# A change to a kernel

A Trainium2 kernel in raw Bass. Each change is traced through the code before it is run; then its result is given, and at the end why.

## The inputs

From the reference program:

~~~python
kernel_name = 'mk_decoder_preln_d2_seqx_r8_7bdd04'
~~~

The reference program's inputs, by name, type and shape:

~~~text
x: float32 [2, 512, 128]
ctx_1024: float32 [2, 154, 128]
L0_attn_w_qkv: float32 [3072, 128]
L0_attn_w_out: float32 [128, 1024]
L0_xattn_Wq: float32 [128, 128]
L0_xattn_bq: float32 [128]
L0_xattn_Wk: float32 [128, 128]
L0_xattn_bk: float32 [128]
L0_xattn_Wv: float32 [128, 128]
L0_xattn_bv: float32 [128]
L0_xattn_Wo: float32 [128, 128]
L0_xattn_bo: float32 [128]
L0_ffn_w_gate: float32 [352, 128]
L0_ffn_w_up: float32 [352, 128]
L0_ffn_w_down: float32 [128, 352]
L1_attn_Wq: float32 [6, 128, 128]
L1_attn_bq: float32 [6, 128]
L1_attn_Wk: float32 [6, 128, 128]
L1_attn_bk: float32 [6, 128]
L1_attn_Wv: float32 [6, 128, 128]
L1_attn_bv: float32 [6, 128]
L1_attn_Wo: float32 [6, 128, 128]
L1_attn_bo: float32 [6, 128]
L1_attn_omega: float32 [6, 8, 8]
L1_attn_g1: float32 [6, 128]
L1_attn_be1: float32 [6, 128]
L1_attn_W1: float32 [6, 128, 512]
L1_attn_bf1: float32 [6, 512]
L1_attn_W2: float32 [6, 512, 128]
L1_attn_bf2: float32 [6, 128]
L1_attn_g2: float32 [6, 128]
L1_attn_be2: float32 [6, 128]
L1_xattn_Wq: float32 [128, 128]
L1_xattn_bq: float32 [128]
L1_xattn_Wk: float32 [128, 128]
L1_xattn_bk: float32 [128]
L1_xattn_Wv: float32 [128, 128]
L1_xattn_bv: float32 [128]
L1_xattn_Wo: float32 [128, 128]
L1_xattn_bo: float32 [128]
L1_ffn_Wqkv: float32 [6, 128, 3072]
L1_ffn_q_scale: float32 [6, 64]
L1_ffn_k_scale: float32 [6, 64]
L1_ffn_Wo: float32 [6, 1024, 128]
L1_ffn_ln_g: float32 [6, 128]
L1_ffn_ln_b: float32 [6, 128]
L1_ffn_W1: float32 [6, 128, 682]
L1_ffn_b1: float32 [6, 682]
L1_ffn_W2: float32 [6, 341, 128]
L1_ffn_b2: float32 [6, 128]
~~~

## The kernel

This version passes the check below. Parts that the changes do not touch are left out, as marked.

~~~python
import math
from contextlib import ExitStack
import concourse.bass as bass
from concourse import mybir
F32 = mybir.dt.float32
BF16 = mybir.dt.bfloat16
I32 = mybir.dt.int32
ALU = mybir.AluOpType
ACT = mybir.ActivationFunctionType
AX = mybir.AxisListType.X
B, T, C = 2, 512, 128
N = B * T
NT = T // 128
S = 154
SH = S // 2
H, D = 16, 64
NP = H // 2
WIN = 32
INNER = H * D
# ... lines 20 to 25 left out
LAYERS = 6
DI = int(128 * 4 * 2 / 3)
DIC = [(0, 128), (128, 128), (256, DI - 256)]
NEG = -1e30
class Signal:
    def __init__(self, book, name, sem):
        self.book = book.setdefault(name, {})
        self.sem, self.name, self.n = sem, name, 0
        self.seen = set()
    def mark(self, key=None):
        self.n += 1
        if key is not None:
            assert key not in self.seen, key
            self.seen.add(key)
            self.book[key] = self.n
        return self.sem, 1
    def at(self, key):
        return self.sem, self.book.get(key, 1)
def build(nc, A, out, book):
    nc.disable_value_cache = True
    with ExitStack() as c:
# ... lines 47 to 50 left out
        def raw(name):
            return c.enter_context(nc.semaphore(name))
        ps = c.enter_context(nc.psum_tensor("ps", [128, 8, 512], F32))
        x = sb("x", [128, N])
        mean_m = sb("mean_m", [128, 128])
        ident = sb("ident", [128, 128])
        identb = sb("identb", [128, 128], BF16)
        band = sb("band", [128, 2, 384], BF16)
        bandw = sb("bandw", [128, 384], BF16)
        eps5 = sb("eps5", [128, 11])
        xc = sb("xc", [128, B, T])
# ... lines 62 to 74 left out
                    return v.rearrange("p (a b) -> p a b", a=dims[0])
                if len(dims) == 3:
                    return v.rearrange("p (a b c) -> p a b c", a=dims[0], b=dims[1])
                return v
        full = [sg(f"full{k}") for k in range(8)]
        free = [sg(f"free{k}") for k in range(8)]
# ... lines 81 to 86 stand in the diff
            for k in banks:
                t = taken[k]
                if t.n > 0:
                    pe.wait_ge(free[k].sem, t.n)
                t.mark()
        def step(eng, sgn, ins):
            ins.then_inc(*sgn.mark(("step", sgn.n)))
            eng.wait_ge(*sgn.at(("step", sgn.n - 1)))
        def read(eng, bank, sgn, key):
            eng.wait_ge(*sgn.at(key))
            eng.sem_inc(free[bank].mark()[0], 1)
        def norm_mean_pe(pe, key, b, bank, src, wait=()):
            for w in wait:
                pe.wait_ge(*w)
            take(pe, bank)
            pe.matmul(ps[:, bank, :], mean_m[:, :], src, start=True, stop=True).then_inc(*full[bank].mark((key, b, "mean")))
        def norm_var_pe(pe, key, b, bank):
            pe.wait_ge(*squared.at((key, b)))
            take(pe, bank)
            pe.matmul(ps[:, bank, :], mean_m[:, :], sq[:, b, :], start=True, stop=True).then_inc(*full[bank].mark((key, b, "var")))
        def norm_pe(pe, key, b, bank, src, wait=()):
            norm_mean_pe(pe, key, b, bank, src, wait)
            norm_var_pe(pe, key, b, bank)
        def norm_sub_dve(dve, key, b, bank, src):
            dve.wait_ge(*full[bank].at((key, b, "mean")))
            dve.tensor_tensor(xc[:, b, :], src, ps[:, bank, :], ALU.subtract).then_inc(*centred.mark((key, b)))
            dve.wait_ge(*centred.at((key, b)))
        def norm_mul_dve(dve, key, b, out_=None):
            dve.wait_ge(*rooted.at((key, b)))
            dve.tensor_tensor(xn[:, b, :] if out_ is None else out_, xc[:, b, :], rs[:, b, :], ALU.mult).then_inc(*normed.mark((key, b)))
        def norm_dve(dve, key, b, bank, src, out_=None):
            norm_sub_dve(dve, key, b, bank, src)
            norm_mul_dve(dve, key, b, out_)
        def norm_sq_act(act, key, b, bank):
            act.wait_ge(*centred.at((key, b)))
            act.sem_inc(free[bank].mark()[0], 1)
            act.activation(sq[:, b, :], xc[:, b, :], ACT.Square).then_inc(*squared.mark((key, b)))
        def norm_root_act(act, key, b, bank, eps, scale=1.0):
            act.wait_ge(*full[bank].at((key, b, "var")))
            step(act, act_step, act.activation(rs[:, b, :], ps[:, bank, :], ACT.Ln, bias=eps5[:, eps:eps + 1], scale=scale))
            act.sem_inc(free[bank].mark()[0], 1)
            act.activation(rs[:, b, :], rs[:, b, :], ACT.Exp, scale=-0.5).then_inc(*rooted.mark((key, b)))
        def norm_act(act, key, b, bank, eps, scale=1.0):
            norm_sq_act(act, key, b, bank)
            norm_root_act(act, key, b, bank, eps, scale)
# ... lines 132 to 135 left out
        Wqkv = ar(3, INNER)
        Wo = ar(NP, C)
        V2 = ar(NT, INNER)
        tab0 = ar(4, T)
# ... lines 140 to 154 left out
        W1 = ar(2 * DI)
        W2 = ar(3, C)
        b1 = ar(6)
        lng = ar(3)
# ... lines 159 to 175 left out
        shifted = sg("shifted")
# ... lines 177 to 187 left out
        Y = 7
# ... lines 189 to 207 left out
        def a_q_pe(pe, key, b, p):
# ... lines 209 to 214 left out
            pe.matmul(ps[:, p % 2, :], Wqkv[:, 0, 128 * p:128 * p + 128], src_of(key, b), start=True, stop=True).then_inc(*full[p % 2].mark((key, b, "q", p)))
        def a_k_pe(pe, key, b, p):
# ... lines 217 to 221 left out
            pe.matmul(ps[:, kk, :], Wqkv[:, 1, 128 * p:128 * p + 128], src_of(key, b), start=True, stop=True).then_inc(*full[kk].mark((key, b, "k", p)))
# ... lines 223 to 398 left out
        def attn_pe(pe, units, l2, hooks, first=dict()):
            a_head_pe(pe, *units[0], l2, first)
            for n, (key, b) in enumerate(units):
                early, late = hooks(key, b)
                a_proj_pe(pe, key, b, l2, early)
                a_steps_pe(pe, key, b, l2, late)
                a_tail_pe(pe, key, b, l2, units[n + 1] if n + 1 < len(units) else None)
# ... lines 406 to 411 left out
        def a_square_act(act, key, b, p):
# ... lines 413 to 415 left out
            act.activation(squares(0, p), ps[:, p % 2, :], ACT.Square).then_inc(*q_sq.mark((key, b, p)))
            act.wait_ge(*full[2 + p % 2].at((key, b, "k", p)))
            act.activation(squares(1, p), ps[:, 2 + p % 2, :], ACT.Square).then_inc(*k_sq.mark((key, b, p)))
# ... lines 419 to 426 left out
        def a_proj_act(act, key, b, l2, hooks):
# ... lines 428 to 434 left out
            if l2:
# ... lines 436 to 438 left out
                act.activation(rn, ps[:, 5, :], ACT.Relu, bias=eps5[:, 6:7]).then_inc(*guarded.mark((key, b)))
                read(act, 5, guarded, (key, b))
                step(act, act_step, act.activation(rn, rn, ACT.Ln, scale=2.0 ** 20, bias=eps5[:, 7:8]))
                act.activation(rn, rn, ACT.Exp, scale=-0.5, bias=eps5[:, 3:4]).then_inc(*n_ready.mark((key, b)))
# ... lines 443 to 460 left out
        def a_exp_act(act, key, b, p, l2):
            for h in range(2):
                i = 2 * (p % 2) + h
                act.wait_ge(*subbed.at((key, b, p, h)))
                act.activation(blocks(P[:, i, :]), shft[:, i, :].rearrange("p (j k) -> p j k", j=4), ACT.Exp,
                               scale=8.0 if l2 else D ** -0.5).then_inc(*exped.mark((key, b, p, h)))
# ... lines 467 to 508 left out
        def attn_act(act, units, l2, hooks, first=dict()):
            a_head_act(act, *units[0], l2, first)
            for n, (key, b) in enumerate(units):
# ... lines 512 to 514 left out
                a_tail_act(act, key, b, l2, units[n + 1] if n + 1 < len(units) else None)
        def a_rope_dve(dve, key, b, p, l2):
            tb = tab if l2 else tab0
# ... lines 518 to 522 left out
            for w, (k, part, squared_) in enumerate(((p % 2, q_part, q_sq), (2 + p % 2, k_part, k_sq))):
# ... lines 524 to 527 left out
                dve.tensor_tensor(tmp[:, i, w, :], ps[:, k, :], tb[:, 2 * w, :], ALU.mult).then_inc(*part.mark((key, b, p, 0)))
                dve.tensor_tensor(sinp[:, i, T * w:T * w + T], ps[:, k, :], tb[:, 2 * w + 1, :], ALU.mult).then_inc(*part.mark((key, b, p, 1)))
                if p >= NP - 2:
                    read(dve, k, part, (key, b, p, 1))
        def a_proj_dve(dve, key, b, l2, hooks):
            for p in range(2, NP):
                a_rope_dve(dve, key, b, p, l2)
                if p in hooks:
                    hooks[p]()
        def a_q_norm_dve(dve, key, b, p):
            dve.wait_ge(*roped.at((key, b, p)))
            dve.wait_ge(*full[3].at((key, b, "spread", p)))
            dve.tensor_tensor(Q[:, p, :], Q[:, p, :], ps[:, 3, :], ALU.mult).then_inc(*q_norm.mark((key, b, p)))
            if p == NP - 1:
                read(dve, 3, q_norm, (key, b, p))
            if p < FIRST:
                dve.wait_ge(*k_added.at((key, b, p)))
                dve.wait_ge(*full[2].at((key, b, "spread", p)))
                dve.tensor_tensor(KT[:, p, :], KT[:, p, :], ps[:, 2, :], ALU.mult).then_inc(*k_first.mark((key, b, p)))
        def a_rest_dve(dve, key, b):
            dve.wait_ge(*high_out.at((key, b)))
            dve.scalar_tensor_tensor(rest, high, eps5[:, 8:9], rn, ALU.mult, ALU.add).then_inc(*rest_out.mark((key, b)))
        def a_parts_dve(dve, key, b):
            dve.wait_ge(*mid_out.at((key, b)))
            dve.wait_ge(*rest_out.at((key, b)))
            dve.scalar_tensor_tensor(three_parts, mid, eps5[:, 9:10], rest, ALU.mult, ALU.add).then_inc(*parts_out.mark((key, b)))
        def a_sum_dve(dve, key, b, p, l2):
            i, g = p % 3, 2 * (p % 2)
            if l2:
                dve.wait_ge(*exped.at((key, b, p, 1)))
                dve.tensor_reduce(nm[:, i, 8:16].rearrange("p (h j) -> p h j", h=2),
                                  P[:, g:g + 2, :].rearrange("p h (j k) -> p h j k", j=4)[:, :, :, 0:KW], AX, ALU.add).then_inc(*added.mark((key, b, p, 1)))
            else:
                for h in range(2):
                    dve.wait_ge(*exped.at((key, b, p, h)))
                    dve.tensor_reduce(nm[:, i, 8 + 4 * h:12 + 4 * h], blocks(P[:, g + h, :]), AX, ALU.add).then_inc(*added.mark((key, b, p, h)))
            dve.wait_ge(*added.at((key, b, p, 1)))
            dve.reciprocal(nm[:, i, 16:24], nm[:, i, 8:16]).then_inc(*inverted.mark((key, b, p)))
        def a_top_dve(dve, key, b, p):
# ... lines 567 to 569 left out
                dve.wait_ge(*full[h].at((key, b, "s", p)))
                dve.tensor_reduce(nm[:, i, 4 * h:4 * h + 4], s4(h), AX, ALU.max).then_inc(*topped.mark((key, b, p, h)))
            for h in range(2):
                dve.wait_ge(*topped.at((key, b, p, h)))
                dve.tensor_tensor(shft[:, 2 * (p % 2) + h, :].rearrange("p (j k) -> p j k", j=4), s4(h),
                                  nm[:, i, 4 * h:4 * h + 4].unsqueeze(2).to_broadcast([128, 4, KW]), ALU.subtract)\
                    .then_inc(*subbed.mark((key, b, p, h)))
# ... lines 577 to 583 stand in the diff
                    first[p]()
            for n, (key, b) in enumerate(units):
                early, late = hooks(key, b)
                a_proj_dve(dve, key, b, l2, early)
                if l2:
                    a_rest_dve(dve, key, b)
                    a_q_norm_dve(dve, key, b, 0)
                    a_parts_dve(dve, key, b)
                if "down" in early:
                    early["down"]()
                for p in range(NP):
                    a_top_dve(dve, key, b, p)
                    if l2 and p + 1 < NP:
                        a_q_norm_dve(dve, key, b, p + 1)
                    a_sum_dve(dve, key, b, p, l2)
                    if p in late:
                        late[p]()
# ... lines 601 to 606 stand in the diff
                read(dve, Y, x_new, (key, b))
                if NP + 2 in late:
                    late[NP + 2]()
        def a_k_raise_pool(pool, key, b, p):
            pool.wait_ge(*k_norm.at((key, b, p)))
            pool.wait_ge(*k_added.at((key, b, p)))
            pool.tensor_tensor(KT[:, p, :], KT[:, p, :], knr[:, p % 2, :], ALU.mult).then_inc(*k_raised.mark((key, b, p)))
        def attn_pool(pool, units, l2):
            for key, b in units:
                for p in range(NP):
                    i = slot(b, p)
                    swap_wait(pool, key, b, p)
                    pool.tensor_tensor(Q[:, p, :], tmp[:, i, 0, :], swp[:, i, 0:T], ALU.add).then_inc(*roped.mark((key, b, p)))
                    pool.tensor_tensor(KT[:, p, :], tmp[:, i, 1, :], swp[:, i, T:2 * T], ALU.add).then_inc(*k_added.mark((key, b, p)))
# ... lines 621 to 623 left out
                for p in range(NP):
                    pool.wait_ge(*inverted.at((key, b, p)))
                    for h in range(2):
                        v = blocks(P[:, 2 * (p % 2) + h, :])
                        pool.tensor_tensor(v, v, nm[:, p % 3, 16 + 4 * h:20 + 4 * h].unsqueeze(2).to_broadcast([128, 4, KW]), ALU.mult)\
# ... lines 629 to 635 left out
        def v2_sp(sp, key, b, i):
            hf, t = i // NT, i % NT
            cs = slice(512 * hf, 512 * hf + 512)
# ... lines 639 to 642 left out
        def attn_sp(sp, key, b, l2, loads=None):
# ... lines 644 to 654 left out
        moved, fwo_in, fw_in = raw("moved"), raw("fwo_in"), raw("fw_in")
        def wo_ready(pe, key):
            if key == "A":
                pe.wait_ge(third_in, 16 * THIRD)
            else:
                pe.wait_ge(fwo_in, 16 * (key[1] + 1))
        def src_ready(pe, key, b):
            if key == "A":
                pe.wait_ge(*normed.at(("A1", b)))
# ... lines 664 to 666 left out
        cols = lambda b: slice(T * b, T * b + T)
# ... lines 668 to 739 left out
        def e_q_pe(pe, b):
            pe.wait_ge(*normed.at(("E1", b)))
            take(pe, 2)
            pe.matmul(ps[:, 2, :], Ew[:, 0, :], xn[:, b, :], start=True, stop=True).then_inc(*full[2].mark(("E", b, "q")))
        def e_k_act(act, b):
            act.wait_ge(*full[1].at(("E", b, "kv")))
            act.activation(ktE[b], ps[:, 1, 0:S], ACT.Identity, bias=Eb[:, 1:2]).then_inc(*k_ready.mark(("E", b)))
        def e_q_act(act, b):
            act.wait_ge(*full[2].at(("E", b, "q")))
            act.activation(qtE[b], ps[:, 2, :], ACT.Identity, bias=Eb[:, 0:1]).then_inc(*q_ready.mark(("E", b)))
# ... lines 750 to 765 left out
        def out_dve(dve, key, b, bias, bank):
            dve.wait_ge(*full[bank].at((key, b, "y")))
            dve.scalar_tensor_tensor(x[:, cols(b)], ps[:, bank, :], bias, x[:, cols(b)], ALU.add, ALU.add)\
                .then_inc(*x_new.mark((key, b)))
            read(dve, bank, x_new, (key, b))
        B_SUM, B_DEN, B_Y = (2, 0), (3, 1), (4, 5)
        def b_qkv_pe(pe, b):
            pe.wait_ge(*normed.at(("B1", b)))
# ... lines 774 to 944 left out
        def w_scale_dve(dve):
            dve.wait_ge(third_in, 16 * THIRD)
            step(dve, dve_step, fp4_scale(dve, Cw, 70, wb))
        def w_spread_dve(dve):
            step(dve, dve_step, dve.tensor_tensor(Wv(), Cw, wide(wb[:, 1, :], 70), ALU.mult))
# ... lines 950 to 1028 left out
        def c_silu_act(act, b, half):
            k0, e_ = (4, 0)[half], eg[:, 2 * half:2 * half + 2, :]
            gate = ps[:, 4:6, 0:I0] if half == 0 else ps[:, 0:2, 0:I0]
# ... lines 1032 to 1068 left out
        def c_h_dve(dve, b):
            for half in range(2):
# ... lines 1071 to 1073 left out
                gate, up = (ps[:, 4:6, 0:I0], ps[:, 6:8, 0:I0]) if half == 0 else (ps[:, 0:2, 0:I0], ps[:, 2:4, 0:I0])
# ... lines 1075 to 1343 left out
        affine, relued = sg("affine"), sg("relued")
# ... lines 1345 to 1487 left out
        def d_down_pe(pe, l, c_, nxt, parts=range(4)):
# ... lines 1489 to 1705 left out
        def d_state_dve(dve, l, b):
            dve.wait_ge(*full[7].at(("D", l, b, "st")))
            dve.tensor_tensor(st[:, 3 * b:3 * b + 3, :].rearrange("p c (g d) -> p (c g) d", g=2), ps[:, 7, 0:384].rearrange("p (c d) -> p c d", d=64),
                              own.unsqueeze(1).to_broadcast([128, 6, 64]), ALU.mult).then_inc(*own_only.mark((l, b)))
            dve.wait_ge(*own_only.at((l, b)))
            dve.sem_inc(state.mark((l, b, 0))[0], 1)
            for ch in range(1, 3):
                dve.tensor_tensor(st[:, 3 * b + ch, :], st[:, 3 * b + ch - 1, :], st[:, 3 * b + ch, :], ALU.add).then_inc(*state.mark((l, b, ch)))
                dve.wait_ge(*state.at((l, b, ch)))
        def d_mask_dve(dve, l, b, ch):
# ... lines 1716 to 1719 left out
            for r in range(4):
                dve.wait_ge(*full[r].at(("D", l, b, ch, r)))
                dve.tensor_tensor(sT[:, ch % 2, r, :].rearrange("p (g i) -> p g i", g=4), ps[:, r, :].rearrange("p (g i) -> p g i", g=4),
                                  tri.unsqueeze(1).to_broadcast([128, 4, 128]), ALU.mult).then_inc(*masked.mark((l, b, ch, r)))
        def d_a_dve(dve, l, c_):
            dve.wait_ge(*full[6].at(("D", l, c_, "num", NT - 1)))
            dve.wait_ge(*d_inverted.at((l, c_)))
            dve.tensor_tensor(num_a[:, c_, :], ps[:, 6, :], recd[:, c_, :], ALU.mult).then_inc(*d_norm.mark((l, c_)))
        def d_centre_dve(dve, key, l, c_, bank, done, w):
            dve.wait_ge(*full[bank].at(("D", l, c_, done)))
            dve.tensor_scalar(xc[:, c_, :], ps[:, bank, :], Dbc[:, l % 2, w:w + 1], None, ALU.add).then_inc(*centred.mark((key, l, c_)))
# ... lines 1731 to 1738 left out
        def d_bias_dve(dve, l):
            dve.wait_ge(*full[5].at(("D", "bias", l)))
# ... lines 1741 to 1745 left out
        def d_om_dve(dve, l):
            if l > 0:
                dve.wait_ge(*full[phi_bank[0][1]].at(("D", l - 1, 1, "phi", 0, 1)))
            dve.tensor_tensor(Om.rearrange("p (a d) -> p a d", d=DS), OmS.rearrange("p (a d) -> p a d", d=DS),
                              omr.unsqueeze(1).to_broadcast([128, 2 * HS, DS]), ALU.mult).then_inc(*om_ready.mark(l))
        def d_scale_norm_dve(dve, key, l, c_):
            dve.wait_ge(*rooted.at((key, l, c_)))
            dve.tensor_tensor(xn[:, c_, :], xc[:, c_, :], rs[:, c_, :], ALU.mult).then_inc(*normed.mark((key, l, c_)))
        def d_sum_x_dve(dve, b):
            o_wait(dve, LAYERS, b)
            dve.tensor_tensor(x[:, cols(b)], x[:, cols(b)], o[:, cols(b)], ALU.add).then_inc(*x_new.mark(("D", b)))
# ... lines 1757 to 1791 left out
        def d_pool(pool):
            for h in range(HALVES):
                l, b = head_of(h)
                for g in range(2):
                    pool.wait_ge(*phi.at((l, b, 0, g)))
                    pool.tensor_tensor(Qf[:, b, g, :], Qz[:, b, 2 * g, :], Qz[:, b, 2 * g + 1, :], ALU.add).then_inc(*q_full.mark((l, b, g)))
# ... lines 1798 to 1834 left out
        def d_sp(sp):
            sp.wait_ge(*x_new.at(("A", 1)))
            for n in range(B * NT):
                sp.dma_start(Vz[:, n, :], A["zero"]).then_inc(d_zero, 16)
            sp.wait_ge(*x_new.at(("B", 1)))
            qkv_weights(sp, 0)
            sp.dma_start(OmS, A["OmS"]).then_inc(d_const, 16)
            sp.dma_start(Bn, A["Bn"]).then_inc(d_const, 16)
            sp.dma_start(own, A["own"]).then_inc(d_const, 16)
            sp.dma_start(centre_m, A["centre_m"]).then_inc(d_const, 16)
            ff_weights_d(sp, 0)
            ff_weights_d(sp, 1)
            for l in range(LAYERS - 1):
# ... lines 1848 to 1853 left out
        gg, f_mul = sg("gg"), sg("f_mul")
        f_const, scl_in, ff_in_ = raw("f_const"), raw("scl_in"), raw("ff_in_")
        tab_made, tab_first = sg("tab_made"), sg("tab_first")
        F_FF = 5 * 16
        xsh = sb("xsh", [128, B, T])
        aside = fix[:, 2112:2112 + N].rearrange("p (b t) -> p b t", b=B)
        fsq, frs, fxn = xc[:, 0, :], rs[:, 0, :], xc[:, 1, :]
        fg = (fix[:, 0:T], fsq)
        centre_f = fix[:, 3265:3393]
        fh = fix[:, T:4 * T].rearrange("p (i t) -> p i t", i=3)
        def f_ff_wait(eng, l):
            eng.wait_ge(ff_in_, F_FF * (l + 1))
        def f_centre_pe(pe, l, b):
            pe.wait_ge(*shifted.at((l, b)))
            take(pe, 6)
            pe.matmul(ps[:, 6, :], centre_f, xsh[:, b, :], start=True, stop=True).then_inc(*full[6].mark(("F1", l, b, "xc")))
        def f0_centre_pe(pe):
            pe.wait_ge(*x_new.at(("aside", 1)))
            take(pe, 6)
            pe.matmul(ps[:, 6, :], centre_f, x[:, cols(1)], start=True, stop=True).then_inc(*full[6].mark(("F0", "xc")))
        def f0_var_pe(pe):
            pe.wait_ge(*squared.at(("F0", 1)))
            take(pe, 7)
            pe.matmul(ps[:, 7, :], mean_m[:, :], fsq, start=True, stop=True).then_inc(*full[7].mark(("F0", "var")))
        def f_var_pe(pe, l, b):
            pe.wait_ge(*squared.at(("F1", l, b)))
            take(pe, 7)
            pe.matmul(ps[:, 7, :], mean_m[:, :], fsq, start=True, stop=True).then_inc(*full[7].mark(("F1", l, b, "var")))
        UP = (7, 7, 2)
        def f_up_pe(pe, l, b, i):
            c0, m = DIC[i]
            if i == 0:
                f_ff_wait(pe, l)
                pe.wait_ge(*affine.at(("F", l, b)))
            take(pe, 6)
            pe.matmul(ps[0:m, 6, :], W1[:, DI + c0:DI + c0 + m], fxn, start=True, stop=True).then_inc(*full[6].mark(("F", l, b, "gate", i)))
            take(pe, UP[i])
            pe.matmul(ps[0:m, UP[i], :], W1[:, c0:c0 + m], fxn, start=True, stop=True).then_inc(*full[UP[i]].mark(("F", l, b, "up", i)))
        def f_down_pe(pe, l, b):
            take(pe, Y)
            for i, (c0, m) in enumerate(DIC):
                pe.wait_ge(*f_mul.at((l, b, i)))
                last = pe.matmul(ps[:, Y, :], W2[0:m, i, :], fh[0:m, i, :], start=i == 0, stop=i == 2)
            last.then_inc(*full[Y].mark(("F", l, b, "f2")))
        def f_before(l, b):
            return (l, b - 1) if b else (l - 1, B - 1) if l else None
        def f_pe_hooks(pe, key, b):
            u = f_before(key[1], b)
            if u is None:
                return {3: lambda: f0_centre_pe(pe), 4: lambda: f0_var_pe(pe)}, {}
# ... lines 1904 to 1919 stand in the diff
        def f0_square_act(act):
            act.wait_ge(*full[6].at(("F0", "xc")))
            act.activation(fsq, ps[:, 6, :], ACT.Square).then_inc(*squared.mark(("F0", 1)))
        def f0_root_act(act):
            act.wait_ge(*full[7].at(("F0", "var")))
            act.activation(frs, ps[:, 7, :], ACT.Ln, bias=eps5[:, 0:1]).then_inc(*f_log.mark("F0"))
            read(act, 7, f_log, "F0")
            act.activation(frs, frs, ACT.Exp, scale=-0.5).then_inc(*rooted.mark(("F0", 1)))
        def f_root_act(act, l, b):
            act.wait_ge(*full[7].at(("F1", l, b, "var")))
            act.activation(frs, ps[:, 7, :], ACT.Ln, bias=eps5[:, 0:1]).then_inc(*f_log.mark((l, b)))
            read(act, 7, f_log, (l, b))
            act.activation(frs, frs, ACT.Exp, scale=-0.5).then_inc(*rooted.mark(("F1", l, b)))
        f_log = sg("f_log")
        def f_xn_act(act, l, b):
            f_ff_wait(act, l)
            act.wait_ge(*normed.at(("F1", l, b)))
            act.activation(fxn, fxn, ACT.Identity, bias=lng[:, 1:2], scale=lng[:, 0:1]).then_inc(*affine.mark(("F", l, b)))
        def f_gelu_act(act, l, b, i):
            m = DIC[i][1]
            act.wait_ge(*full[6].at(("F", l, b, "gate", i)))
            if i == 2:
                act.wait_ge(*f_mul.at((l, b, 0)))
            act.activation(fg[i % 2][0:m, :], ps[0:m, 6, :], ACT.Gelu, bias=b1[0:m, 3 + i:4 + i]).then_inc(*gg.mark((l, b, i)))
            read(act, 6, gg, (l, b, i))
        def f_exp_table(act):
            act.preload_act_table_set("natural_log_exp_and_others")
        def f_move_act(act, l, b):
            act.wait_ge(*x_new.at(("Ff", l, b)))
            step(act, act_step, act.activation(xsh[0:64, b, :], x[0:64, cols(b)], ACT.Copy))
            act.activation(xsh[64:128, b, 1:T], x[64:128, T * b:T * b + T - 1], ACT.Copy).then_inc(moved, 1)
        def f_tab_act(act, l, i):
            act.wait_ge(scl_in, 16 * (l + 1))
            act.wait_ge(*k_part.at((("F", l - 1), B - 1, NP - 1, 1)))
            for j in (2 * i, 2 * i + 1):
                ins = act.activation(tab[:, j, :], tab0[:, j, :], ACT.Copy, scale=scl[:, i:i + 1])
            ins.then_inc(*tab_made.mark((l, i)))
        def f_act_hooks(act, key, b):
# ... lines 1958 to 1961 left out
            if b == B - 1 and l + 1 < LAYERS:
                late[4], late[5] = lambda: f_tab_act(act, l + 1, 0), lambda: f_tab_act(act, l + 1, 1)
            def last():
                f_gelu_act(act, *u, 2)
                f_exp_table(act)
            return ({3: lambda: f_square_act(act, *u), 4: lambda: f_root_act(act, *u), 5: lambda: f_xn_act(act, *u), 6: lambda: f_gelu_act(act, *u, 0),
                     7: lambda: f_gelu_act(act, *u, 1), "up": last}, late)
# ... lines 1969 to 1980 stand in the diff
        def aside_dve(dve, b):
            dve.tensor_copy(aside[:, b, :], x[:, cols(b)]).then_inc(*x_new.mark(("aside", b)))
            dve.wait_ge(*x_new.at(("aside", b)))
        def f0_scale_dve(dve):
            dve.wait_ge(*rooted.at(("F0", 1)))
            dve.tensor_tensor(x[:, cols(1)], ps[:, 6, :], frs, ALU.mult).then_inc(*normed.mark(("F0", 1)))
            read(dve, 6, normed, ("F0", 1))
            shift_dve(dve, 1, (moved, 1))
        def f_shift_dve(dve, l, b):
            dve.wait_ge(*x_new.at((("F", l), b)))
            shift_dve(dve, b, shifted.mark((l, b)))
        def f_scale_dve(dve, l, b):
            dve.wait_ge(*rooted.at(("F1", l, b)))
            dve.tensor_tensor(fxn, ps[:, 6, :], frs, ALU.mult).then_inc(*normed.mark(("F1", l, b)))
            read(dve, 6, normed, ("F1", l, b))
        def f_mul_dve(dve, l, b, i):
            m = DIC[i][1]
            dve.wait_ge(*full[UP[i]].at(("F", l, b, "up", i)))
            dve.wait_ge(*gg.at((l, b, i)))
            dve.scalar_tensor_tensor(fh[0:m, i, :], ps[0:m, UP[i], :], b1[0:m, i:i + 1], fg[i % 2][0:m, :], ALU.add, ALU.mult).then_inc(*f_mul.mark((l, b, i)))
            read(dve, UP[i], f_mul, (l, b, i))
        def f_add_dve(dve, l, b):
            dve.wait_ge(*full[Y].at(("F", l, b, "f2")))
            dve.scalar_tensor_tensor(x[:, cols(b)], ps[:, Y, :], lng[:, 2:3], x[:, cols(b)], ALU.add, ALU.add).then_inc(*x_new.mark(("Ff", l, b)))
            read(dve, Y, x_new, ("Ff", l, b))
        def f_tab_dve(dve, l):
            dve.wait_ge(scl_in, 16 * (l + 1))
            dve.wait_ge(f_const, 80)
            for j in range(4):
                ins = dve.tensor_scalar(tab[:, j, :], tab0[:, j, :], scl[:, j // 2:j // 2 + 1], None, ALU.mult)
            ins.then_inc(*tab_first.mark(l))
            dve.wait_ge(*tab_first.at(l))
        def f_dve_hooks(dve, key, b):
            l = key[1]
            u = f_before(l, b)
            early, late = {}, {}
            def multiply():
                f_mul_dve(dve, *u, 1)
                f_mul_dve(dve, *u, 2)
            if u is not None:
                early = {4: lambda: f_scale_dve(dve, *u), 6: lambda: f_mul_dve(dve, *u, 0), 7: multiply,
                         "down": lambda: f_add_dve(dve, *u)}
            else:
                early[5] = lambda: f0_scale_dve(dve)
            late[NP + 2] = lambda: f_shift_dve(dve, l, b)
            return early, late
        def f_dve(dve):
            def second():
# ... lines 2029 to 2043 stand in the diff
            return A[name][128 * l:128 * l + 128, :]
        def f_w_sp(sp, l):
            if l > 0:
                sp.wait_ge(*v_ready.at((("F", l - 1), B - 1, 2 * NT - 1)))
            sp.dma_start(scl, of_layer("F_scl", l)).then_inc(scl_in, 16)
            for a in range(3):
                if l > 0 and a > 0:
                    sp.wait_ge(*topped.at((("F", l - 1), B - 1, 2 * a + 1, 1)))
                sp.dma_start(Wqkv[:, a, :], of_layer("F_w", l)[:, INNER * a:INNER * a + INNER]).then_inc(fw_in, 16)
        def f_wo_sp(sp, l):
            sp.dma_start(Wo.rearrange("p a b -> p (a b)"), of_layer("F_wo", l)).then_inc(fwo_in, 16)
        def f_ff_sp(sp, l):
            for dst, name in ((W1, "F_w1"), (W2.rearrange("p a b -> p (a b)"), "F_w2"), (b1, "F_b1"), (lng[:, 0:2], "F_ln"), (lng[:, 2:3], "F_b2")):
                sp.dma_start(dst, of_layer(name, l)).then_inc(ff_in_, 16)
        def f_wo_next_sp(sp, l):
            sp.wait_ge(*x_new.at((("F", l - 1), B - 1)))
            f_wo_sp(sp, l)
        def f_sp(sp):
            sp.wait_ge(*x_new.at(("D", 1)))
            for dst, name in ((tab0, "tabF"), (ssel, "ssel"), (spr, "spr"), (sprb, "sprb"), (centre_f, "centre_m")):
                sp.dma_start(dst, A[name]).then_inc(f_const, 16)
# ... lines 2065 to 2067 left out
            sp.wait_ge(*zeroed.at("F"))
            for l in range(LAYERS):
                attn_sp(sp, ("F", l), 0, True, (lambda: f_wo_next_sp(sp, l)) if l > 0 else None)
                if l > 0:
                    sp.wait_ge(*x_new.at(("Ff", l - 1, B - 1)))
                    f_ff_sp(sp, l)
                attn_sp(sp, ("F", l), 1, True)
                if l + 1 < LAYERS:
                    sp.wait_ge(*(tab_made.at((l, 1)) if l else tab_first.at(0)))
                    f_w_sp(sp, l + 1)
# ... lines 2078 to 2089 stand in the diff
            for b in range(B):
# ... lines 2091 to 2107 stand in the diff
            e_pe(pe)
            f_pe(pe)
        @block.scalar
# ... lines 2111 to 2118 stand in the diff
            act.wait_ge(third_in, 16 * THIRD)
            b_act(act)
            c_act(act)
            d_act(act)
            e_act(act)
            f_act(act)
# ... lines 2125 to 2134 stand in the diff
            c_dve(dve)
            d_dve(dve)
            e_dve(dve)
            f_dve(dve)
        @block.gpsimd
        def _(pool):
            pool.memset(V2, 0.0)
            pool.memset(P, 0.0).then_inc(*zeroed.mark("A"))
            attn_pool(pool, A_UNITS, False)
# ... lines 2144 to 2148 left out
PAIRED = [half * (D // 2) + i for i in range(D // 2) for half in range(2)]
# ... lines 2150 to 2155 left out
def more(a, f, np):
# ... lines 2157 to 2168 left out
    for j, n in enumerate(("gate", "up")):
# ... lines 2170 to 2178 left out
    L = LAYERS
# ... lines 2180 to 2185 left out
    a["D_w1"] = rows(lay("W1"))
    a["D_w2"] = rows(lay("W2").reshape(L, 4, 128, 128).transpose(0, 2, 1, 3).reshape(L, 128, 512))
# ... lines 2188 to 2194 left out
    a["F_w"] = rows(three(g("Wqkv")).reshape(L, 128, 3 * INNER))
# ... lines 2196 to 2199 left out
    def parts(v):
# ... lines 2201 to 2211 left out
def kernel(**inp):
# ... lines 2213 to 2238 left out
    half = np.arange(0, D, 2, dtype=np.float32)
# ... lines 2240 to 2257 left out
    for turn in range(2):
        nc = bacc.Bacc("TRN2", target_bir_lowering=False, num_devices=1)
        A = {k: nc.dram_tensor(f"in_{k}", v.shape, mybir.dt.from_np(v.dtype), kind="ExternalInput").ap() for k, v in a.items()}
# ... lines 2261 to 2264 left out
~~~

## The check

Each version is built for the chip and then run in the instruction-level simulator with its race detector on. The run must end, and the outputs must be finite and agree with the reference within bounds. A version can fail by a data race, a semaphore race, a deadlock, NaN or inf, wrong values, a read of memory that it has not written, or a refusal by the build. The simulator fills memory that was never written with NaN and refuses most reads of bytes that still belong to an earlier tile. The race detector takes semaphore waits and drains, with what follows from them, as order. Queue order serves between TensorE's matmuls and transposes, except in the row-tile case below; on another engine it does not order a compute instruction's write after an earlier compute instruction's read, whatever the distance. It also counts as data races, when nothing orders them, two engines on one PSUM bank and 32-partition quadrant, reads included; two matmuls from different row tiles of one tiling mode into one bank and quadrant; and two Pool instructions in which different Q7 cores both read or both write the same 16 partitions, the cores being counted from each operand's start partition. A wait on an engine's compute instruction covers its earlier compute instructions. Most reads of SBUF or PSUM bytes last written under another tensor's name are refused, padding included.

## Change 1, to the kernel above

~~~diff
--- before.py
+++ after.py
@@ -81,6 +81,7 @@
         taken = [Signal(book, f"taken{k}", None) for k in range(8)]
         dve_step, act_step = sg("dve_step"), sg("act_step")
         first_in, second_in, third_in, stored = raw("first_in"), raw("second_in"), raw("third_in"), raw("stored")
+        aw_in, tab_in = raw("aw_in"), raw("tab_in")
         centred, squared, rooted, normed = sg("centred"), sg("squared"), sg("rooted"), sg("normed")
         x_new = sg("x_new")
         def take(pe, *banks):
@@ -577,7 +578,7 @@
             if p == NP - 1:
                 for h in range(2):
                     read(dve, h, subbed, (key, b, p, h))
-        def attn_dve(dve, units, l2, hooks, first=dict()):
+        def attn_dve(dve, units, l2, hooks, first=dict(), end=None):
             for p in range(2):
                 a_rope_dve(dve, *units[0], p, l2)
                 if p in first:
@@ -601,6 +602,9 @@
                 if n + 1 < len(units):
                     for p in range(2):
                         a_rope_dve(dve, *units[n + 1], p, l2)
+                if end and n + 1 == len(units):
+                    end()
+                    break
                 dve.wait_ge(*full[Y].at((key, b, "y")))
                 dve.tensor_tensor(x[:, T * b:T * b + T], x[:, T * b:T * b + T], ps[:, Y, :], ALU.add)\
                     .then_inc(*x_new.mark((key, b)))
@@ -1904,16 +1908,113 @@
             return ({3: lambda: f_centre_pe(pe, *u), 4: lambda: f_var_pe(pe, *u), 6: lambda: f_up_pe(pe, *u, 0), 7: lambda: f_up_pe(pe, *u, 1),
                      "up": lambda: f_up_pe(pe, *u, 2), "down": lambda: f_down_pe(pe, *u)}, {})
         F_UNITS = [(("F", l), b) for l in range(LAYERS) for b in range(B)]
+        EB, HT = B - 1, T // 2
+        E_GATE, E_UP, E_VAR = (0, 1, 2), (3, 4, 5), 5
+        def half(s):
+            return slice(HT * s, HT * s + HT)
+        def x_half(s):
+            return slice(T * EB + HT * s, T * EB + HT * s + HT)
+        def end_up_pe(pe, s, i):
+            c0, m = DIC[i]
+            if i == 0:
+                pe.wait_ge(*affine.at(("end", s)))
+            if s == 0:
+                take(pe, E_GATE[i], E_UP[i])
+            pe.matmul(ps[0:m, E_GATE[i], half(s)], W1[:, DI + c0:DI + c0 + m], fxn[:, half(s)], start=True, stop=True)\
+                .then_inc(*full[E_GATE[i]].mark(("end", "gate", s, i)))
+            pe.matmul(ps[0:m, E_UP[i], half(s)], W1[:, c0:c0 + m], fxn[:, half(s)], start=True, stop=True)\
+                .then_inc(*full[E_UP[i]].mark(("end", "up", s, i)))
+        def end_down_pe(pe, s):
+            if s == 0:
+                take(pe, Y)
+            for i, (c0, m) in enumerate(DIC):
+                pe.wait_ge(*f_mul.at(("end", s, i)))
+                last = pe.matmul(ps[:, Y, half(s)], W2[0:m, i, :], fh[0:m, i, half(s)], start=i == 0, stop=i == 2)
+            last.then_inc(*full[Y].mark(("end", "f2", s)))
+        def end_pe(pe):
+            f_ff_wait(pe, LAYERS - 1)
+            take(pe, 6)
+            for s in range(2):
+                pe.wait_ge(*shifted.at(("end", s, 1)))
+                pe.matmul(ps[:, 6, half(s)], centre_f, xsh[:, EB, half(s)], start=True, stop=True).then_inc(*full[6].mark(("end", "xc", s)))
+            take(pe, E_VAR)
+            for s in range(2):
+                pe.wait_ge(*squared.at(("end", s)))
+                pe.matmul(ps[:, E_VAR, half(s)], mean_m[:, :], fsq[:, half(s)], start=True, stop=True).then_inc(*full[E_VAR].mark(("end", "var", s)))
+            for i in range(3):
+                end_up_pe(pe, 0, i)
+            end_up_pe(pe, 1, 0)
+            end_up_pe(pe, 1, 1)
+            end_down_pe(pe, 0)
+            end_up_pe(pe, 1, 2)
+            end_down_pe(pe, 1)
+        def end_act(act):
+            for s in range(2):
+                act.wait_ge(*full[6].at(("end", "xc", s)))
+                act.activation(fsq[:, half(s)], ps[:, 6, half(s)], ACT.Square).then_inc(*squared.mark(("end", s)))
+            for s in range(2):
+                act.wait_ge(*full[E_VAR].at(("end", "var", s)))
+                act.activation(frs[:, half(s)], ps[:, E_VAR, half(s)], ACT.Ln, bias=eps5[:, 0:1]).then_inc(*f_log.mark(("end", s)))
+                act.wait_ge(*f_log.at(("end", s)))
+                act.activation(frs[:, half(s)], frs[:, half(s)], ACT.Exp, scale=-0.5).then_inc(*rooted.mark(("end", s)))
+            read(act, E_VAR, f_log, ("end", 1))
+            act.preload_act_table_set("gelu_and_others")
+            f_ff_wait(act, LAYERS - 1)
+            for s in range(2):
+                act.wait_ge(*normed.at(("end", s)))
+                act.activation(fxn[:, half(s)], fxn[:, half(s)], ACT.Identity, bias=lng[:, 1:2], scale=lng[:, 0:1]).then_inc(*affine.mark(("end", s)))
+            for s in range(2):
+                for i in range(3):
+                    m = DIC[i][1]
+                    act.wait_ge(*full[E_GATE[i]].at(("end", "gate", s, i)))
+                    if i == 2:
+                        act.wait_ge(*f_mul.at(("end", s, 0)))
+                    act.activation(fg[i % 2][0:m, half(s)], ps[0:m, E_GATE[i], half(s)], ACT.Gelu, bias=b1[0:m, 3 + i:4 + i]).then_inc(*gg.mark(("end", s, i)))
+                    if s == 1:
+                        read(act, E_GATE[i], gg, ("end", s, i))
+        def end_mul_dve(dve, s, i):
+            m = DIC[i][1]
+            dve.wait_ge(*full[E_UP[i]].at(("end", "up", s, i)))
+            dve.wait_ge(*gg.at(("end", s, i)))
+            dve.scalar_tensor_tensor(fh[0:m, i, half(s)], ps[0:m, E_UP[i], half(s)], b1[0:m, i:i + 1], fg[i % 2][0:m, half(s)], ALU.add, ALU.mult)\
+                .then_inc(*f_mul.mark(("end", s, i)))
+            if s == 1:
+                read(dve, E_UP[i], f_mul, ("end", s, i))
+        def end_out_dve(dve, s):
+            dve.wait_ge(*full[Y].at(("end", "f2", s)))
+            dve.scalar_tensor_tensor(aside[:, EB, half(s)], ps[:, Y, half(s)], lng[:, 2:3], aside[:, EB, half(s)], ALU.add, ALU.add)\
+                .then_inc(*x_new.mark(("out", s)))
+            if s == 1:
+                read(dve, Y, x_new, ("out", s))
+        def end_dve(dve):
+            dve.wait_ge(*x_new.at(("Ff", LAYERS - 1, 0)))
+            dve.tensor_tensor(x[:, cols(0)], x[:, cols(0)], aside[:, 0, :], ALU.add).then_inc(*x_new.mark(("F_end", 0)))
+            dve.wait_ge(*full[Y].at((("F", LAYERS - 1), EB, "y")))
+            for s in range(2):
+                dve.tensor_tensor(x[:, x_half(s)], x[:, x_half(s)], ps[:, Y, half(s)], ALU.add).then_inc(*x_new.mark(("end", s)))
+                dve.wait_ge(*x_new.at(("end", s)))
+                dve.tensor_copy(xsh[0:64, EB, half(s)], x[0:64, x_half(s)]).then_inc(*shifted.mark(("end", s, 0)))
+                lo = 1 if s == 0 else HT
+                dve.tensor_copy(xsh[64:128, EB, lo:HT * s + HT], x[64:128, T * EB + lo - 1:T * EB + HT * s + HT - 1]).then_inc(*shifted.mark(("end", s, 1)))
+            read(dve, Y, x_new, ("end", 1))
+            dve.tensor_tensor(aside[:, EB, :], aside[:, EB, :], x[:, cols(EB)], ALU.add).then_inc(*x_new.mark("sum"))
+            for s in range(2):
+                dve.wait_ge(*rooted.at(("end", s)))
+                dve.tensor_tensor(fxn[:, half(s)], ps[:, 6, half(s)], frs[:, half(s)], ALU.mult).then_inc(*normed.mark(("end", s)))
+            read(dve, 6, normed, ("end", 1))
+            for i in range(3):
+                end_mul_dve(dve, 0, i)
+            end_mul_dve(dve, 1, 0)
+            end_mul_dve(dve, 1, 1)
+            dve.wait_ge(*x_new.at("sum"))
+            end_out_dve(dve, 0)
+            end_mul_dve(dve, 1, 2)
+            end_out_dve(dve, 1)
         def f_pe(pe):
             pe.wait_ge(f_const, 80)
             pe.wait_ge(*zeroed.at("F"))
             attn_pe(pe, F_UNITS, True, lambda key, b: f_pe_hooks(pe, key, b), {1: lambda: e_y_pe(pe, 1)})
-            u = (LAYERS - 1, B - 1)
-            f_centre_pe(pe, *u)
-            f_var_pe(pe, *u)
-            for i in range(3):
-                f_up_pe(pe, *u, i)
-            f_down_pe(pe, *u)
+            end_pe(pe)
         def f_square_act(act, l, b):
             act.wait_ge(*full[6].at(("F1", l, b, "xc")))
             act.activation(fsq, ps[:, 6, :], ACT.Square).then_inc(*squared.mark(("F1", l, b)))
@@ -1969,12 +2070,7 @@
         def f_act(act):
             act.wait_ge(*zeroed.at("F"))
             attn_act(act, F_UNITS, True, lambda key, b: f_act_hooks(act, key, b), {0: lambda: e_bias_act(act, 1)})
-            u = (LAYERS - 1, B - 1)
-            f_square_act(act, *u)
-            f_root_act(act, *u)
-            f_xn_act(act, *u)
-            for i in range(3):
-                f_gelu_act(act, *u, i)
+            end_act(act)
         def shift_dve(dve, b, done):
             step(dve, dve_step, dve.tensor_copy(xsh[0:64, b, :], x[0:64, cols(b)]))
             dve.tensor_copy(xsh[64:128, b, 1:T], x[64:128, T * b:T * b + T - 1]).then_inc(*done)
@@ -2029,15 +2125,7 @@
                 out_dve(dve, "E", 1, Eb[:, 3:4], E_OUT[1])
                 dve.wait_ge(*x_new.at(("E", 1)))
                 aside_dve(dve, 1)
-            attn_dve(dve, F_UNITS, True, lambda key, b: f_dve_hooks(dve, key, b), {1: second})
-            u = (LAYERS - 1, B - 1)
-            f_scale_dve(dve, *u)
-            for i in range(3):
-                f_mul_dve(dve, *u, i)
-            f_add_dve(dve, *u)
-            dve.wait_ge(*x_new.at(("Ff", *u)))
-            for b in range(B):
-                dve.tensor_tensor(x[:, cols(b)], x[:, cols(b)], aside[:, b, :], ALU.add).then_inc(*x_new.mark(("F_end", b)))
+            attn_dve(dve, F_UNITS, True, lambda key, b: f_dve_hooks(dve, key, b), {1: second}, lambda: end_dve(dve))
         def f_pool(pool):
             attn_pool(pool, F_UNITS, True)
         def of_layer(name, l):
@@ -2078,12 +2166,12 @@
         A_UNITS = [("A", b) for b in range(B)]
         block = c.enter_context(nc.Block())
         first = ((x[:, :], "x"), (mean_m[:, :], "mean_m"), (eps5[:, :], "eps5"))
-        second = ((ident[:, :], "ident"), (identb[:, :], "identb"), (band[:, :, :], "band"), (bandw[:, :], "bandw"), (tab0, "tab0"), (Wqkv, "A_w"))
+        second = ((ident[:, :], "ident"), (identb[:, :], "identb"), (band[:, :, :], "band"), (bandw[:, :], "bandw"))
         third = ((Wo, "A_wo"), (ctxT, "ctx"), (Bw, "B_w"), (Bb, "B_b"), (Ew, "E_w"), (Eb, "E_b"), (hmask, "hmask"), (rem_in, "rem_in"), (ones_m, "ones_m"), (ones_r, "ones_r"), (sel, "sel"), (Cw, "C_w"), (tri, "tri"))
         assert len(third) == THIRD
         @block.sync
         def _(sp):
-            for parts, sem in ((first, first_in), (second, second_in), (third, third_in)):
+            for parts, sem in ((first, first_in), (((Wqkv, "A_w"),), aw_in), (((tab0, "tab0"),), tab_in), (second, second_in), (third, third_in)):
                 for dst, name in parts:
                     sp.dma_start(dst, A[name]).then_inc(sem, 16)
             sp.wait_ge(*zeroed.at("A"))
@@ -2091,17 +2179,22 @@
                 attn_sp(sp, "A", b, False)
             d_sp(sp)
             f_sp(sp)
-            sp.wait_ge(*x_new.at(("F_end", 1)))
-            sp.dma_start(out, x[:, :]).then_inc(stored, 16)
-            sp.wait_ge(stored, 16)
+            sp.wait_ge(*x_new.at(("F_end", 0)))
+            sp.dma_start(out[:, cols(0)], x[:, cols(0)]).then_inc(stored, 16)
+            for s in range(2):
+                sp.wait_ge(*x_new.at(("out", s)))
+                sp.dma_start(out[:, x_half(s)], aside[:, EB, half(s)]).then_inc(stored, 16)
+            sp.wait_ge(stored, 48)
         @block.tensor
         def _(pe):
             pe.wait_ge(first_in, 16 * len(first))
-            for b in range(B):
-                norm_pe(pe, "A1", b, b, x[:, cols(b)])
-            pe.wait_ge(second_in, 16 * len(second))
-            attn_pe(pe, A_UNITS, False, lambda key, b: ({}, {} if b == 0 else {
-                1: lambda: norm_mean_pe(pe, "B1", 0, 3, x[:, cols(0)], (x_new.at(("A", 0)),)), 3: lambda: norm_var_pe(pe, "B1", 0, 3)}))
+            norm_mean_pe(pe, "A1", 0, 0, x[:, cols(0)])
+            norm_mean_pe(pe, "A1", 1, 6, x[:, cols(1)])
+            norm_var_pe(pe, "A1", 0, 0)
+            pe.wait_ge(aw_in, 16)
+            attn_pe(pe, A_UNITS, False, lambda key, b: ({7: lambda: pe.wait_ge(second_in, 16 * len(second))} if b == 0 else {}, {} if b == 0 else {
+                1: lambda: norm_mean_pe(pe, "B1", 0, 3, x[:, cols(0)], (x_new.at(("A", 0)),)), 3: lambda: norm_var_pe(pe, "B1", 0, 3)}),
+                {0: lambda: norm_var_pe(pe, "A1", 1, 6)})
             b_pe(pe)
             c_pe(pe)
             d_pe(pe)
@@ -2111,8 +2204,8 @@
         def _(act):
             act.preload_act_table_set("natural_log_exp_and_others")
             act.wait_ge(first_in, 16 * len(first))
-            for b in range(B):
-                norm_act(act, "A1", b, b, 10, 1.0 + 1e-6)
+            norm_act(act, "A1", 0, 0, 10, 1.0 + 1e-6)
+            norm_act(act, "A1", 1, 6, 10, 1.0 + 1e-6)
             act.wait_ge(*zeroed.at("A"))
             attn_act(act, A_UNITS, False, lambda key, b: ({}, {} if b == 0 else {
                 2: lambda: norm_sq_act(act, "B1", 0, 3), 4: lambda: norm_root_act(act, "B1", 0, 3, 0)}))
@@ -2125,10 +2218,10 @@
         @block.vector
         def _(dve):
             dve.wait_ge(first_in, 16 * len(first))
-            for b in range(B):
-                norm_dve(dve, "A1", b, b, x[:, cols(b)])
-            dve.wait_ge(second_in, 16 * len(second))
-            attn_dve(dve, A_UNITS, False, lambda key, b: ({}, {5: lambda: w_scale_dve(dve), 7: lambda: w_spread_dve(dve)} if b == 0 else {
+            norm_dve(dve, "A1", 0, 0, x[:, cols(0)])
+            norm_sub_dve(dve, "A1", 1, 6, x[:, cols(1)])
+            dve.wait_ge(tab_in, 16)
+            attn_dve(dve, A_UNITS, False, lambda key, b: ({3: lambda: norm_mul_dve(dve, "A1", 1)} if b == 0 else {}, {5: lambda: w_scale_dve(dve), 7: lambda: w_spread_dve(dve)} if b == 0 else {
                 0: lambda: w_unit_dve(dve), 1: lambda: w_add_dve(dve), 2: lambda: norm_sub_dve(dve, "B1", 0, 3, x[:, cols(0)]),
                 3: lambda: w_subtract_dve(dve), 4: lambda: w_back_dve(dve), 5: lambda: norm_mul_dve(dve, "B1", 0)}))
             b_dve(dve)
~~~

### Trace

1. Hunks, in order.
- Two raw semaphores, `aw_in` and `tab_in`.
- `attn_dve` gains `end`; on the last unit it calls `end()` and breaks before the Y wait, add and read.
- New `end_*` functions: banks 0-7, halves of 256 columns, buffers `xsh`, `fsq`, `frs`, `fxn`, `fg`, `fh`, `aside`; keys `("end", ...)`, `("out", s)`, `"sum"`.
- `f_pe`, `f_act` and `f_dve` call `end_pe`, `end_act` and `end_dve` in place of the old last-unit tail.
- Loads: `Wqkv` goes to `aw_in`, `tab0` to `tab_in`, and four entries stay in `second`.
- SP output: one store of x for b=0 and two half stores from `aside`; the final wait is 48.
- PE, ACT and DVE starts: "A1" b=1 moves to bank 6, with its var matmul in `first[0]`, its multiply in early hook 3 and the second_in wait in early hook 7.

2. Load semaphores. `aw_in` receives one DMA of 16 and PE waits 16. `tab_in` receives one DMA of 16 and DVE waits 16. `second` now has 4 entries, so its wait is 64, met by four DMAs. Each wait needs the full total of its own semaphore, so no partial count can meet it.

3. Does DVE still need `second_in`? The wait `dve.wait_ge(second_in, ...)` is gone. The printed DVE rope reads `tb = tab if l2 else tab0`, covered by `tab_in`. Readers of `ident`, `identb`, `band` and `bandw` lie in omitted lines; PE waits for them in hook 7, before the steps of unit 0. The printed `a_top_dve` reads scores only after `full[h]`, so it follows that PE wait. No printed line contradicts the split.

4. Can the start deadlock? PE issues mean b=0 in bank 0, mean b=1 in bank 6, then var b=0 in bank 0, whose `take` waits for `free[0]` = 1. ACT raises it in `norm_sq_act` after `centred("A1",0)`, which DVE marks after the mean. ACT then does root b=0, square b=1, and waits for the bank-6 var. PE reaches that in `first[0]` during its head, whose source needs `normed("A1",0)`; DVE produces this from `rooted("A1",0)` without any b=1 root. `norm_mul_dve` for b=1 waits for `rooted("A1",1)` only at p=3. The printed lines form no cycle; the bodies of `a_head_pe` and `a_head_act` are left out.

5. The `break`. It skips the Y add and `read(dve, Y, ...)`. `end_dve` waits `full[Y].at((("F", 5), 1, "y"))`, adds both halves, then calls `read(dve, Y, x_new, ("end", 1))`. One free increment replaces one, so `end_down_pe`'s `take(pe, Y)` is satisfied. Late hook `NP + 2` (the shift) is skipped too; `end_dve` writes `xsh` itself.

6. Shift indices. s=0: `lo = 1`, destination columns 1..255 from x columns 512..766, 255 each. s=1: `lo = 256`, destination 256..511 from x columns 767..1022, 256 each; column 767 belongs to half 0 and is covered by the wait on `("end", 0)`. Column 0 keeps what earlier layers relied on. Shapes agree.

7. Bank 6 in `end_pe`, run by hand. PE takes bank 6 once, waits `shifted("end",0,1)`, writes `ps[:, 6, 0:256]`, and increments `full[6]`. For s=1 it waits only `shifted("end", 1, 1)`, then writes `ps[:, 6, 256:512]`. ACT for s=0 waits `full[6].at(("end","xc",0))` and reads `ps[:, 6, 0:256]` with `Square`. Is that read ordered against the second matmul? The matmul depends on DVE's `shifted`, and DVE at that point has waited on `full[Y]` and its own `x_new`, nothing from ACT's new square. In the other direction, ACT waits only for the first matmul before its first square. Nothing orders the pair.

8. Do disjoint columns excuse it? 512 fp32 columns are one 2 KiB bank, and both accesses span partitions 0-127, hence all four quadrants. The Trainium skill on PSUM states that two engines on one bank and quadrant collide even at disjoint columns, and that guarding must be by bank × quadrant. The check counts this as a data race too. The finding stands regardless of which instruction runs sooner in time.

9. Bank 5 (var). PE's s=1 matmul waits `squared("end",1)`. ACT issues both squares, then Ln of half 0 after `full[5]` var 0. The wait on `squared` covers neither that Ln nor anything later. PE's write to half 1 and ACT's read of half 0 are again unordered in one bank.

10. Gate and up banks. `end_up_pe(1, 0)` calls no `take`; it waits `affine("end",1)`, which ACT marks before Gelu of s=0. So writes to banks 0 and 3 are unordered against Gelu(0,0) and `end_mul_dve(0,0)`, the same fault. By contrast `end_up_pe(1, 2)` follows `end_down_pe(0)`, which waited `f_mul(0,2)`; that covers the reads of banks 2 and 5.

11. Bank Y at the end. `end_down_pe(1)` waits `f_mul("end",1,2)`, issued by DVE after `end_out_dve(0)`; a wait on an engine covers its earlier instructions, so that pair is ordered.

12. Accumulation flags. In each bank the second half's `start=True` clears bits only, after the first half's group has closed, so half 0's data survives. No wrong sum follows.

13. Output. `stored` gets three DMAs of 16, total 48, and each store waits for its own `x_new` key. `"sum"` is waited for before `aside` is updated again.

14. Weighing. No printed line gives a deadlock, a build refusal or unwritten data. The unordered PE write and ACT read of bank 6 comes first in the new tail, followed by banks 5, 0, 3, 1 and 4. It is structural, so the forecast is that the race detector reports a PSUM bank conflict between the half-1 matmul and the half-0 `Square`.

Verdict before the run: it fails with a data race (chance of passing: 5 in 100).

### Result

The version failed with a data race.

~~~text
PsumBankConflict: PSUM bank conflict (core 0): PE WRITE(ps) and the earlier Activation READ(ps) both use PSUM bank 6, partitions 0-31, and nothing orders them: the earlier instruction is Activation instruction #1596 and engine PE is only synchronized with Activation instructions through #1595.
Prior Instruction I-16944 : ACT Activation wait:S[full6]>=246 out=[dt.float32@xc_set:[[1024, 128], [1, 256]]] in=[dt.float32@ps_set+3072:[[4096, 128], [1, 256]], 0, 1, 0] func=ActivationFunctionType.Square  update:S[squared]++1
Current Instruction I-13113 :  PE Matmult wait:S[shifted]>=15 out=[dt.float32@ps_set+3328:[[4096, 128], [1, 256]]] in=[dt.float32@xsh_set+768:[[1024, 128], [1, 256]], dt.float32@fix_set+3265:[[3400, 128], [1, 128]]] start_tensor_calc=True stop_tensor_calc=True tile_size=(128, 128) tile_position=(0, 0)  update:S[full6]++1
~~~

## Trying a fix

Step 7 found it: Activation #1596, waiting full6 >= 246, is the half-0 `Square`; the PE write at ps+3328, waiting shifted >= 15, is the half-1 centring matmul. Steps 9 and 10 extend it. Step 11 errs: `f_mul("end", 1, 0)` precedes `end_out_dve(0)`, so bank 7 races too.

~~~diff
--- before.py
+++ after.py
@@ -1921,4 +1921,6 @@
             if s == 0:
                 take(pe, E_GATE[i], E_UP[i])
+            else:
+                pe.wait_ge(*f_mul.at(("end", 0, i)))
             pe.matmul(ps[0:m, E_GATE[i], half(s)], W1[:, DI + c0:DI + c0 + m], fxn[:, half(s)], start=True, stop=True)\
                 .then_inc(*full[E_GATE[i]].mark(("end", "gate", s, i)))
@@ -1928,4 +1930,6 @@
             if s == 0:
                 take(pe, Y)
+            else:
+                pe.wait_ge(*x_new.at(("out", 0)))
             for i, (c0, m) in enumerate(DIC):
                 pe.wait_ge(*f_mul.at(("end", s, i)))
@@ -1951,8 +1955,8 @@
         def end_act(act):
             for s in range(2):
-                act.wait_ge(*full[6].at(("end", "xc", s)))
+                act.wait_ge(*full[6].at(("end", "xc", 1)))
                 act.activation(fsq[:, half(s)], ps[:, 6, half(s)], ACT.Square).then_inc(*squared.mark(("end", s)))
             for s in range(2):
-                act.wait_ge(*full[E_VAR].at(("end", "var", s)))
+                act.wait_ge(*full[E_VAR].at(("end", "var", 1)))
                 act.activation(frs[:, half(s)], ps[:, E_VAR, half(s)], ACT.Ln, bias=eps5[:, 0:1]).then_inc(*f_log.mark(("end", s)))
                 act.wait_ge(*f_log.at(("end", s)))
~~~

ACT now reads banks 6 and 5 only after both matmuls there. PE writes half 1 of each gate and up bank after `f_mul("end", 0, i)`, which also covers the Gelu, and of bank 7 after `("out", 0)`. Every awaited instruction depends only on PE work issued earlier, so no cycle appears. No semaphore count changes. The remaining risk is a second fault in the tail resting on left-out lines, such as a bank release. Chance of passing: 85 in 100.

The patched version passed the check.

The pass shows all three hunks together leave no reported conflict; none was tested alone, and the patched version was not run on a chip. The patch cures the fault by ordering accesses within each shared bank. It gives up the overlap of the half-0 `Square` and `Ln` with half 1's matmuls into banks 6 and 5. The `f_mul` wait for `i` = 2 is redundant, since `end_down_pe(pe, 0)` already waits for it.

## Why change 1 failed

The check and the Trainium skill's PSUM page decide the case: two engines must be ordered by bank and quadrant, not by address. Before the change, `f_centre_pe` called `take(pe, 6)` before each full-width matmul and so waited for the previous reader's `free`.

A run on a chip can be harmed: that page measures a TensorE write overlapping a ScalarE read at disjoint columns as `PSUM_COLLISION`, and states that colliding readers mostly get wrong data. This kernel's overlap on a chip is not run.

The trace in hindsight. Step 7 decided it, with step 8's bank rule.

Step 11 is false: "so that pair is ordered". Within `end_down_pe(1)` the matmuls for `i` 0 and 1 wait only for multiplies that DVE issues before `end_out_dve(0)`. Step 14's list of later banks, "5, 0, 3, 1 and 4", therefore lacks 7.

The failing run shows bank 6 only. Steps 9 and 10 agree with the code, but that run did not reach a report on them, and the patched version orders those banks without testing each alone.

Steps 3 and 4 rested partly on left-out lines.

To carry over. When a PSUM tile is split by columns within one bank, accesses by different engines that share a quadrant of that bank must still be ordered, in either direction. Either a part's write waits for the other engines' reads of the earlier part, or those reads wait until the write is done. Check this for every matmul of an accumulation group, or give the parts separate banks.
